# A change to a kernel

A Trainium2 kernel in Tile. Each change is traced through the code before it is run; then its result is given, and at the end why.

## The inputs

From the reference program:

~~~python
kernel_name = 'mk_recurrent_d1_jaxref_r4_cca3bb'
_drawn_inputs = setup_inputs
def setup_inputs(seed: int=0):
    np.random.seed(seed)
    _w = jnp.asarray
    def _L0_attn_setup():
        import jax, jax.numpy as jnp
        import numpy as np
        BATCH, SEQ, D_MODEL, N_HEADS, D_HEAD = (2, 512, 512, 16, 128)
        ATTN_SCALE = np.sqrt(D_HEAD).astype(np.float32)
        IGNORE = jnp.float32(-100000.0)
        key = jax.random.key(seed)
        ks = jax.random.split(key, 5)
        init = 1.0 / np.sqrt(D_MODEL)
        return {'x': jax.random.normal(ks[0], (BATCH, SEQ, D_MODEL), jnp.float32), 'W_Q': jax.random.normal(ks[1], (N_HEADS, D_MODEL, D_HEAD), jnp.float32) * init, 'W_K': jax.random.normal(ks[2], (N_HEADS, D_MODEL, D_HEAD), jnp.float32) * init, 'W_V': jax.random.normal(ks[3], (N_HEADS, D_MODEL, D_HEAD), jnp.float32) * init, 'W_O': jax.random.normal(ks[4], (N_HEADS, D_HEAD, D_MODEL), jnp.float32) * init, 'b_Q': jnp.zeros((N_HEADS, D_HEAD), jnp.float32), 'b_K': jnp.zeros((N_HEADS, D_HEAD), jnp.float32), 'b_V': jnp.zeros((N_HEADS, D_HEAD), jnp.float32), 'b_O': jnp.zeros((D_MODEL,), jnp.float32)}
    _L0_attn_in = _L0_attn_setup()
    def _L0_ffn_setup():
        import jax, jax.numpy as jnp
        import numpy as np
        HIDDEN = 512
        INTER = 1408
        B, S = (2, 512)
        def _ternary(key, shape):
            return jax.random.randint(key, shape, -1, 2).astype(jnp.float32)
        key = jax.random.key(seed)
        ks = jax.random.split(key, 7)
        x = jax.random.normal(ks[0], (B, S, HIDDEN), dtype=jnp.float32)
        gate_w = _ternary(ks[1], (INTER, HIDDEN))
        up_w = _ternary(ks[2], (INTER, HIDDEN))
        down_w = _ternary(ks[3], (HIDDEN, INTER))
        gate_s = jax.random.uniform(ks[4], (INTER,), minval=0.01, maxval=0.1, dtype=jnp.float32)
        up_s = jax.random.uniform(ks[5], (INTER,), minval=0.01, maxval=0.1, dtype=jnp.float32)
        down_s = jax.random.uniform(ks[6], (HIDDEN,), minval=0.01, maxval=0.1, dtype=jnp.float32)
        return {'x': x, 'gate_w': gate_w, 'up_w': up_w, 'down_w': down_w, 'gate_s': gate_s, 'up_s': up_s, 'down_s': down_s}
    _L0_ffn_in = _L0_ffn_setup()
    _d = {'L0_attn_x': _L0_attn_in['x'], 'L0_attn_W_Q': _L0_attn_in['W_Q'], 'L0_attn_W_K': _L0_attn_in['W_K'], 'L0_attn_W_V': _L0_attn_in['W_V'], 'L0_attn_W_O': _L0_attn_in['W_O'], 'L0_attn_b_Q': _L0_attn_in['b_Q'], 'L0_attn_b_K': _L0_attn_in['b_K'], 'L0_attn_b_V': _L0_attn_in['b_V'], 'L0_attn_b_O': _L0_attn_in['b_O'], 'L0_ffn_gate_w': _L0_ffn_in['gate_w'], 'L0_ffn_up_w': _L0_ffn_in['up_w'], 'L0_ffn_down_w': _L0_ffn_in['down_w'], 'L0_ffn_gate_s': _L0_ffn_in['gate_s'], 'L0_ffn_up_s': _L0_ffn_in['up_s'], 'L0_ffn_down_s': _L0_ffn_in['down_s']}
    _x0 = _d['L0_attn_x']
    _d['L0_attn_x'] = jax.random.normal(jax.random.fold_in(jax.random.key(seed), 1), (4, 512, 512), dtype=_x0.dtype)
    del _x0
    return _d
def setup_inputs(seed=0):
    import zlib
    import numpy as np
    out = dict(_drawn_inputs(seed))
    spreads = {'L0_attn_b_Q': (0.0, 0.315),
     'L0_attn_b_K': (0.0, 0.8),
     'L0_attn_b_V': (0.0, 0.1),
     'L0_attn_b_O': (0.0, 0.1)}
    factors = {}
    for name, (base, spread) in spreads.items():
        noise = np.random.default_rng([zlib.crc32(name.encode()), seed]).standard_normal(out[name].shape)
        drawn = base * np.exp(spread * noise) if base else spread * noise
        out[name] = jnp.asarray(drawn.astype(out[name].dtype))
    for name, factor in factors.items():
        out[name] = (out[name] * factor).astype(out[name].dtype)
    return out
~~~

## The kernel

This version passes the check below.

~~~python
import math
from contextlib import ExitStack
import concourse.bass as bass
import concourse.tile as tile
from concourse import mybir
from concourse.bass import ts
from concourse.masks import make_causal_mask, make_identity
from concourse._compat import with_exitstack
F32 = mybir.dt.float32
F32R = mybir.dt.float32r
I32 = mybir.dt.int32
AF = mybir.ActivationFunctionType
ALU = mybir.AluOpType
AX = mybir.AxisListType
PSUM = bass.MemoryType.PSUM
P = 128
HG = 2
IGNORE = -100000.0
EPS = 1e-5
BIG = 3.0e38
WARM = 20
LINGER = 8
LOW_BITS = (1 << 12) - 1
class Split:
    def __init__(self, hi, lo):
        self.hi, self.lo = hi, lo
    def __getitem__(self, at):
        return Split(self.hi[at], self.lo[at])
    @property
    def hi32(self):
        return self.hi.bitcast(F32)
@with_exitstack
def kernel_body(
    ctx: ExitStack,
    tc: tile.TileContext,
    x: bass.AP,
    w_q: bass.AP,
    w_k: bass.AP,
    w_v: bass.AP,
    w_o: bass.AP,
    consts: bass.AP,
    b_o: bass.AP,
    gate_w: bass.AP,
    up_w: bass.AP,
    down_w: bass.AP,
    down_s: bass.AP,
    out: bass.AP,
):
    nc = tc.nc
    B, S, D = x.shape
    H, E = w_o.shape[0], w_o.shape[1]
    NF = gate_w.shape[0]
    ND = D // P
    NT = S // P
    NG = H // HG
    SCALE = 1.0 / math.sqrt(E)
    const = ctx.enter_context(tc.tile_pool(name="const", bufs=1))
    keep = ctx.enter_context(tc.tile_pool(name="keep", bufs=1))
    dram = ctx.enter_context(tc.tile_pool(name="dram", bufs=1, space=bass.MemoryType.DRAM))
    xnT = [
        Split(
            keep.tile([P, ND, S], F32R, name=f"xh{b}", tag=f"xh{b}"),
            keep.tile([P, ND, S], F32R, name=f"xl{b}", tag=f"xl{b}"),
        )
        for b in range(B)
    ]
    acc_d = [
        [dram.tile([P, D], F32, name=f"acc{b}_{t}", tag=f"acc{b}_{t}") for t in range(NT)]
        for b in range(B)
    ]
    def mm3(ps, a, b, first, last):
        nc.tensor.matmul(ps, a.hi, b.lo, start=first, stop=False)
        nc.tensor.matmul(ps, a.hi, b.hi, start=False, stop=False)
        nc.tensor.matmul(ps, a.lo, b.hi, start=False, stop=last)
    def mm3_all(ps, pairs):
        todo = [
            (getattr(a, i), getattr(b, k))
            for i, k in (("hi", "hi"), ("lo", "hi"), ("hi", "lo"))
            for a, b in pairs
        ]
        for n, (l, r) in enumerate(todo):
            nc.tensor.matmul(ps, l, r, start=n == 0, stop=n == len(todo) - 1)
            if side:
                side.pop(0)()
    side = []
    with ExitStack() as at:
        lnp = at.enter_context(tc.tile_pool(name="lnp", bufs=NT))
        small = at.enter_context(tc.tile_pool(name="small", bufs=8))
        rawp = at.enter_context(tc.tile_pool(name="rawp", bufs=4))
        wqkp = at.enter_context(tc.tile_pool(name="wqkp", bufs=2))
        wvop = at.enter_context(tc.tile_pool(name="wvop", bufs=1))
        qkp = at.enter_context(tc.tile_pool(name="qkp", bufs=1))
        vp = at.enter_context(tc.tile_pool(name="vp", bufs=2 * NT))
        pp = at.enter_context(tc.tile_pool(name="pp", bufs=1))
        zp = at.enter_context(tc.tile_pool(name="zp", bufs=HG + 1))
        ap = at.enter_context(tc.tile_pool(name="ap", bufs=4))
        ps_st = at.enter_context(tc.tile_pool(name="ps_st", bufs=3, space=PSUM))
        ps_mm = at.enter_context(tc.tile_pool(name="ps_mm", bufs=5, space=PSUM))
        x_in = {}
        def load_x(b, t):
            xt = lnp.tile([P, D], F32, name="xt", tag="xt")
            nc.sync.dma_start(out=xt, in_=x[b, ts(t, P), :])
            x_in[b, t] = xt
        ident = const.tile([P, P], F32, name="ident")
        mask = const.tile([P, S], F32, name="mask")
        eps = const.tile([P, 1], F32, name="eps")
        def load_const(src, shape, name):
            t = const.tile(shape, F32, name=name)
            nc.gpsimd.dma_start(out=t, in_=src)
            return t
        load_on = [nc.sync]
        def stage(src, name):
            r = rawp.tile([P, D], F32, name=name, tag="raw")
            load_on[0].dma_start(out=r, in_=src)
            return r
        def split_w(dst, raw, on=nc.gpsimd):
            nc.scalar.copy(dst.hi, raw)
            on.tensor_tensor(dst.lo, raw, dst.hi32, ALU.subtract)
        def flat(s):
            return Split(s.hi.rearrange("p c e -> p (c e)"), s.lo.rearrange("p c e -> p (c e)"))
        def weight(pool, shape, name, tag):
            return Split(
                pool.tile(shape, F32R, name=name + "h", tag=tag + "h"),
                pool.tile(shape, F32R, name=name + "l", tag=tag + "l"),
            )
        wq, wk, wv, wo = {}, {}, {}, {}
        pending = []
        def split_pending(n, on=nc.gpsimd):
            for due, dst, raw in [p for p in pending if p[0] <= n]:
                split_w(dst, raw, on)
            pending[:] = [p for p in pending if p[0] > n]
        def prepare(due, dst, src, name):
            pending.append((due, dst, stage(src, name)))
        def prepare_qk(h, due, due_k=None):
            for d, src, n, when in ((wq, w_q, "wq", due), (wk, w_k, "wk", due_k or due)):
                d[h] = weight(wqkp, [P, ND, E], f"{n}{h}", n)
                prepare(when, flat(d[h]), src[h].rearrange("p c e -> p (c e)"), f"{n}r{h}")
        def prepare_v(g, due):
            wv[g] = weight(wvop, [P, ND, HG * E], f"wv{g}", "wv")
            half = ND // 2
            for i in range(2):
                c = slice(i * half, (i + 1) * half)
                src = w_v[g][:, c, :].rearrange("p c e -> p (c e)")
                prepare(due, flat(wv[g][:, c, :]), src, f"wvr{g}_{i}")
        def prepare_o(g, due):
            wo[g] = weight(wvop, [P, HG, D], f"wo{g}", "wo")
            for i in range(HG):
                prepare(due, wo[g][:, i, :], w_o[g * HG + i], f"wor{g}_{i}")
        xn_of, lo_of = {}, {}
        mv_of, ln_of = {}, {}
        def ln_stats(b, tt):
            mv = small.tile([P, len(tt), 2], F32, name="mv")
            for k, t in enumerate(tt):
                st = small.tile([P, 6], F32, name="st")
                nc.vector.bn_stats(out=st, in_=x_in[b, t])
                nc.vector.bn_aggr(out=mv[:, k, :], in_=st)
            mv_of[b, tuple(tt)] = mv
        def ln_sd(b, tt):
            mv = mv_of.pop((b, tuple(tt)))
            sd = small.tile([P, len(tt)], F32, name="sd")
            nc.scalar.activation(sd, mv[:, :, 1], AF.Sqrt, bias=eps)
            for k, t in enumerate(tt):
                ln_of[b, t] = mv[:, k, :], sd[:, k : k + 1]
        def table(func):
            nc.scalar.activation(small.tile([P, 1], F32, name="junk"), eps, func)
        def warm_up(n=WARM):
            junk = ps_st.tile([P, NT, P], F32, name="warm", tag="st")
            for k in range(n):
                nc.tensor.transpose(junk[:, k % NT, :], ident, ident)
        def ln_normalize(b, t):
            xt = x_in.pop((b, t))
            mv, sd = ln_of.pop((b, t))
            rstd = small.tile([P, 1], F32, name="rstd")
            nc.vector.reciprocal(rstd, sd)
            xn = lnp.tile([P, D], F32, name="xn")
            nc.vector.tensor_scalar(xn, xt, mv[:, 0:1], rstd, ALU.subtract, ALU.mult)
            xn_of[b, t] = xn
        def ln_transpose(b, t):
            for step in ln_transposes(b, t):
                step()
        def ln_transposes(b, t):
            xn = xn_of.pop((b, t))
            pool, tag = ((ps_st, "st"), (ps_mm, "mm"))[t % 2]
            to = xnT[b][:, :, ts(t, P)]
            tr = []
            def step(c):
                if c == 0:
                    tr.append(pool.tile([P, ND, P], F32, name="tr", tag=tag))
                nc.tensor.transpose(tr[0][:, c, :], xn[:, ts(c, P)], ident)
                if c == ND - 1:
                    nc.scalar.copy(to.hi, tr[0])
                    lo_of[b, t] = lambda: nc.vector.tensor_tensor(
                        to.lo, tr[0], to.hi32, ALU.subtract
                    )
            return [lambda c=c: step(c) for c in range(ND)]
        def ln_low(b, t):
            lo_of.pop((b, t))()
        v_of = {}
        def project_v(g, b, t):
            ps = ps_mm.tile([P, HG * E], F32, name="psv", tag="mm")
            mm3_all(ps, [(xnT[b][:, c, ts(t, P)], wv[g][:, c, :]) for c in range(ND)])
            v = weight(vp, [P, HG * E], f"v{g}_{b}_{t}", "v")
            nc.scalar.copy(v.hi, ps)
            nc.vector.tensor_tensor(v.lo, ps, v.hi32, ALU.subtract)
            v_of.setdefault((g, b), []).append(v)
        def project(b, h, w, bias, name, parts=1):
            both = qkp.tile([P, 2, S], F32R, name=name, tag=name)
            q = Split(both[:, 0, :], both[:, 1, :])
            q.both = both
            for k in range(parts):
                at_ = ts(k, S // parts)
                ps = ps_mm.tile([P, S // parts], F32, name="ps" + name, tag="mm")
                mm3_all(ps, [(w[:, c, :], xnT[b][:, c, at_]) for c in range(ND)])
                yield
                nc.scalar.activation(q.hi[:, at_], ps, AF.Identity, bias=bias[:, h : h + 1])
                nc.vector.scalar_tensor_tensor(
                    q.lo[:, at_], ps, bias[:, h : h + 1], q.hi32[:, at_], ALU.add, ALU.subtract
                )
            yield q
        PACK = ((3,), (2,), (1, 0))
        Q = 32
        NQ = P // Q
        NS = NT * (NT + 1) // 2
        row = [t * (t + 1) // 2 * P for t in range(NT)]
        slot = [j * NT - j * (j - 1) // 2 for j in range(NT)]
        def softmax(qT, kT, between):
            p = pp.tile([P, NS * P], F32, name="p", tag="p")
            of = [p[:, row[t] : row[t] + (t + 1) * P] for t in range(NT)]
            nmax = {}
            for pack in PACK:
                sc = ps_st.tile([P, S], F32, name="sc", tag="st")
                at_ = 0
                where = {}
                for t in pack:
                    n = (t + 1) * P
                    where[t] = sc[:, at_ : at_ + n]
                    if t > 0:
                        mm3(where[t], qT[:, ts(t, P)], kT[:, :n], True, True)
                    at_ += n
                if 0 in pack:
                    two = sc[:, at_ - P : at_ + P]
                    nc.tensor.matmul(two, qT.hi[:, :P], kT.both[:, :, :P], start=True, stop=False)
                    nc.tensor.matmul(where[0], qT.lo[:, :P], kT.hi[:, :P], start=False, stop=True)
                for t in pack:
                    n = (t + 1) * P
                    add = mask[:, S - n :]
                    if t == 0:
                        add = small.tile([P, P], F32, name="add", bufs=1)
                        nc.vector.tensor_tensor(add, two[:, P:], mask[:, S - P :], ALU.add)
                    nmax[t] = small.tile([P, 1], F32, name="nmax", bufs=8)
                    nc.vector.tensor_tensor_reduce(
                        out=of[t],
                        in0=where[t],
                        in1=add,
                        scale=-SCALE,
                        scalar=BIG,
                        op0=ALU.add,
                        op1=ALU.min,
                        accum_out=nmax[t],
                    )
            for pack in PACK:
                for t in pack:
                    tot = small.tile([P, 1], F32, name="tot", bufs=8)
                    rtot = small.tile([P, 1], F32, name="rtot", bufs=8)
                    nc.scalar.activation(
                        of[t], of[t], AF.Exp, bias=nmax[t], scale=-1.0, accum_out=tot
                    )
                    nc.vector.reciprocal(rtot, tot)
                    if between:
                        between.pop(0)()
                    nc.gpsimd.tensor_scalar(of[t], of[t], rtot, 1.0, ALU.mult, ALU.mult)
            return of
        def turn_p(of):
            sq = pp.tile([P, NQ, NS, Q], F32, name="sq", tag="sq")
            for pack in PACK:
                for t in pack:
                    for j in range(0, t + 1, 2):
                        n = min(2, t + 1 - j)
                        s0 = slot[j] + t - j
                        step = slot[j + 1] + t - j - 1 - s0 if n > 1 else 1
                        src = of[t][:, j * P : (j + n) * P]
                        dst = sq[:, :, s0 : s0 + (n - 1) * step + 1 : step, :]
                        nc.vector.transpose(
                            dst.rearrange("p a s i -> p s a i"),
                            src.rearrange("p (s a i) -> p s a i", s=n, i=Q),
                        )
            by_query = dram.tile([NQ, Q, NQ, NS * Q], F32, name="turn", tag="turn", bufs=2)
            nc.sync.dma_start(
                out=by_query.rearrange("b j a s -> (b j) (a s)"),
                in_=sq.rearrange("p a s i -> p (a s i)"),
            )
            raw = pp.tile([P, NQ, NS * Q], F32, name="ptr", tag="ptr", bufs=2)
            for a in range(NQ):
                nc.sync.dma_start(
                    out=raw[ts(a, Q)], in_=by_query[:, :, a, :].rearrange("b j s -> j b s")
                )
            return raw
        def p_split():
            both = pp.tile([P, 2, NS, P], F32R, name="pt", tag="pt")
            pt = Split(both[:, 0], both[:, 1])
            pt.both = both
            return pt
        def split_p(raw, shared):
            pt = p_split()
            half = NQ // 2
            for k in range(0, NQ, half):
                src = raw[:, k : k + half].rearrange("p b (s i) -> p b s i", i=Q)
                def dst(part):
                    return part[:, :, k * Q : (k + half) * Q].rearrange(
                        "p s (b i) -> p b s i", i=Q
                    )
                nc.scalar.copy(dst(pt.hi), src)
                on = nc.gpsimd if shared and k == 0 else nc.vector
                on.tensor_tensor(dst(pt.lo), src, dst(pt.hi32), ALU.subtract)
            return pt
        def transpose_p(of):
            pt = p_split()
            pairs = [(j, t) for j in range(NT) for t in range(j, NT)]
            for s0 in range(0, NS, NT):
                n = min(NT, NS - s0)
                tr = ps_st.tile([P, n, P], F32, name="trp", tag="st")
                for k in range(n):
                    j, t = pairs[s0 + k]
                    nc.tensor.transpose(tr[:, k, :], of[t][:, ts(j, P)], ident)
                to = pt[:, s0 : s0 + n, :]
                nc.scalar.copy(to.hi, tr)
                nc.vector.tensor_tensor(to.lo, tr, to.hi32, ALU.subtract)
            return pt
        def attend(h, pt, vs, joined):
            z = ps_mm.tile([P, NT, P], F32, name="z", tag="mm")
            last = NT - 1
            e = ts(h % HG, E)
            s_ = slot[last]
            todo = []
            for part, other in (("hi", "hi"), ("lo", "hi"), ("hi", "lo")):
                for j in range(last) if joined else (0, last, *range(1, last)):
                    v = getattr(vs[j], part)[:, e]
                    p_ = getattr(pt, other)[:, slot[j] : slot[j] + NT - j, :]
                    todo.append((z[:, j:, :], v, p_))
            for k, (o, v, p_) in enumerate(todo):
                nc.tensor.matmul(o, v, p_, start=k == 0, stop=k == len(todo) - 1)
            if joined:
                z2 = ps_mm.tile([P, 2, P], F32, name="z2", tag="mm")
                nc.tensor.matmul(z2, vs[last].hi[:, e], pt.both[:, :, s_, :], start=True, stop=False)
                nc.tensor.matmul(
                    z2[:, 0], vs[last].lo[:, e], pt.hi[:, s_, :], start=False, stop=True
                )
            zT = weight(zp, [P, NT, P], f"z{h}", "z")
            bias = bv_sb[:, h : h + 1]
            def leave(at_, src):
                nc.scalar.activation(zT.hi[:, at_], src, AF.Identity, bias=bias)
                nc.vector.scalar_tensor_tensor(
                    zT.lo[:, at_], src, bias, zT.hi32[:, at_], ALU.add, ALU.subtract
                )
            if not joined:
                leave(slice(0, NT), z)
                return zT
            leave(slice(0, last), z[:, :last])
            rest = small.tile([P, 2, P], F32, name="rest", bufs=1)
            nc.scalar.copy(rest, z2)
            nc.vector.tensor_tensor(rest[:, 0], rest[:, 0], rest[:, 1], ALU.add)
            nc.vector.tensor_tensor(rest[:, 1], z[:, last], rest[:, 0], ALU.add)
            leave(last, rest[:, 1])
            return zT
        acc_in = {}
        def load_acc(g, b, t, a=None):
            if g > 0:
                if a is None:
                    a = ap.tile([P, D], F32, name="a", tag="a")
                nc.scalar.dma_start(out=a, in_=acc_d[b][t])
                acc_in[b, t] = a
        def project_out(g, b, t, zTs):
            ps = ps_mm.tile([P, D], F32, name="pso", tag="mm")
            for i in range(HG):
                mm3(ps, zTs[i][:, t, :], wo[g][:, i, :], i == 0, i == HG - 1)
            if g == 0:
                a = ap.tile([P, D], F32, name="a", tag="a")
                nc.vector.tensor_tensor(a, ps, bo_bc, ALU.add)
            else:
                a = acc_in.pop((b, t))
                nc.vector.tensor_tensor(a, ps, a, ALU.add)
            nc.sync.dma_start(out=acc_d[b][t], in_=a)
        def small_const():
            t = const.tile([P, 3 * H + 2 * NF], F32, name="consts")
            nc.scalar.dma_start(out=t, in_=consts)
            parts, at_ = [], 0
            for n in (H, H, H, NF, NF):
                parts.append(t[:, at_ : at_ + n])
                at_ += n
            return parts
        n_ffn = 3 * NF
        bits = const.tile([P, D], I32, name="bits")
        looks, looking = list(range(n_ffn)), []
        def load_look():
            if looks:
                k = looks.pop(0)
                src = (gate_w, up_w, down_w)[k % 3][k // 3]
                if k % 3 < 2:
                    src = src.rearrange("p c i -> p (c i)")
                raw = lnp.tile([P, D], F32, name=f"look{k}", tag="xt")
                nc.scalar.dma_start(out=raw, in_=src)
                looking.append(raw)
        def look():
            if looking:
                raw = looking.pop(0)
                nc.vector.tensor_tensor(bits, bits, raw.bitcast(I32), ALU.bitwise_or)
        def low_bits():
            nc.vector.tensor_single_scalar(bits, bits, LOW_BITS, ALU.bitwise_and)
            low = const.tile([P, 1], F32, name="low")
            nc.vector.tensor_reduce(low, bits, AX.X, ALU.max)
            return low
        def any_of(low):
            tot = ps_mm.tile([1, 1], F32, name="lows", tag="mm")
            nc.tensor.matmul(tot, low, ones, start=True, stop=True)
            got = const.tile([1, 1], I32, name="inexact")
            nc.vector.tensor_copy(got, tot)
            return got
        with tc.manual_schedule():
            nc.gpsimd.memset(eps, EPS)
            load_x(0, 0)
            load_x(0, 1)
            prepare_qk(0, -4, -3)
            load_x(0, 2)
            load_x(0, 3)
            prepare_v(0, -2)
            bq_sb, bk_sb, bv_sb, gs_sb, us_sb = small_const()
            table(AF.Sqrt)
            make_identity(nc, ident)
            warm_up()
            nc.gpsimd.memset(bits, 0)
            ones = const.tile([P, 1], F32, name="ones")
            nc.gpsimd.memset(ones, 1.0)
            nc.gpsimd.memset(mask, 0.0)
            make_causal_mask(nc, mask[:, S - P :], mask_val=IGNORE / SCALE)
            for t in range(2):
                ln_stats(0, [t])
                ln_sd(0, [t])
            ln_normalize(0, 0)
            ln_normalize(0, 1)
            split_pending(-4)
            ln_transpose(0, 0)
            ln_transpose(0, 1)
            split_pending(-3)
            ln_stats(0, [2, 3])
            ln_low(0, 0)
            ln_low(0, 1)
            ln_sd(0, [2, 3])
            table(AF.Exp)
            ln_normalize(0, 2)
            ln_normalize(0, 3)
            split_pending(-2, nc.vector)
            prepare_qk(1, -1)
            q_of = project(0, 0, wq[0], bq_sb, "q", 2)
            k_of = project(0, 0, wk[0], bk_sb, "k", 2)
            next(q_of)
            next(k_of)
            ln_transpose(0, 2)
            ln_transpose(0, 3)
            ln_low(0, 2)
            ln_low(0, 3)
            project_v(0, 0, 0)
            next(q_of)
            next(k_of)
            qT = next(q_of)
            kT = next(k_of)
            split_pending(-1)
            for t in range(NT):
                load_x(1, t)
            bo_bc = load_const(b_o.broadcast_to([P, D]), [P, D], "bo_bc")
            ds_bc = load_const(down_s.broadcast_to([P, D]), [P, D], "ds_bc")
            load_on[0] = nc.scalar
            heads = [(g, b, i) for g in range(NG) for b in range(B) for i in range(HG)]
            zs = {}
            inexact, before, raw = None, None, None
            def attend_last(before, pt):
                g, b, i = before
                joined = B * HG < heads.index(before) < len(heads) - 3
                zs.setdefault((g, b), []).append(attend(g * HG + i, pt, v_of[g, b], joined))
            for n, (g, b, i) in enumerate(heads):
                h = g * HG + i
                nxt = heads[n + 1] if n + 1 < len(heads) else None
                gb = g * B + b
                prev = divmod(gb - 1, B) if gb > 0 else None
                ln_next = g == 0 and i == 0 and b + 1 < B
                ln_b = None
                if g == 0 and (b, i) == (0, 0):
                    ln_b = 1
                if g == 0 and i == HG - 1 and b + 2 < B:
                    ln_b = b + 2
                def fill(ks):
                    for t in ks:
                        if i == 0 and not (n == 0 and t == 0):
                            project_v(g, b, t)
                        if i == HG - 1 and prev is not None:
                            project_out(*prev, t, zs[prev])
                early = n < HG * HG or nxt is None
                if n == 1:
                    pt = split_p(raw, B * HG < n < len(heads) - 2)
                norms = [lambda t=t: ln_normalize(b + 1, t) for t in range(NT)] if ln_next else []
                of = softmax(qT, kT, norms if n > 0 else [])
                if n > 1 and early:
                    pt = split_p(raw, B * HG < n < len(heads) - 2)
                look()
                half = NT // 2 if nxt is not None else NT - 1
                fill(range(0, half))
                if nxt is not None:
                    raw_next = turn_p(of)
                if not early:
                    pt = split_p(raw, B * HG < n < len(heads) - 2)
                split_pending(n)
                if prev is not None:
                    cut = NT // 2 if n + HG < len(heads) else NT - 1
                    for t in range(cut) if i == 0 else range(cut, NT):
                        load_acc(*prev, t)
                if nxt is None:
                    for k, tag in enumerate(("wvh", "wvl")):
                        two = wvop.tile([P, 2, D], F32, name=f"a_last{k}", tag=tag)
                        for t in range(2):
                            load_acc(g, b, 2 * k + t, two[:, t, :])
                per_g = B * HG
                if (b, i) == (0, HG - 1):
                    prepare_o(g, n + 1)
                if g + 1 < NG:
                    if (b, i) == (1, HG - 1):
                        prepare_qk((g + 1) * HG, (g + 1) * per_g - 2)
                    if (b, i) == (2, HG - 1):
                        prepare_v(g + 1, (g + 1) * per_g - 1)
                    if (b, i) == (B - 1, 0):
                        prepare_qk((g + 1) * HG + 1, (g + 1) * per_g - 1)
                if g > 0:
                    load_look()
                if nxt is not None:
                    if ln_b is not None and n != 1:
                        ln_stats(ln_b, range(NT))
                    nh = nxt[0] * HG + nxt[2]
                    *_, qT = project(nxt[1], nh, wq[nh], bq_sb, "q")
                    if n == 0:
                        ln_sd(ln_b, range(NT))
                        table(AF.Exp)
                    while norms:
                        norms.pop(0)()
                if nxt is not None:
                    *_, kT = project(nxt[1], nh, wk[nh], bk_sb, "k")
                    raw = raw_next
                if before is not None:
                    attend_last(before, pt)
                if n == 1:
                    ln_stats(ln_b, range(NT))
                if ln_b is not None and n > 0:
                    ln_sd(ln_b, range(NT))
                    table(AF.Exp)
                if ln_next:
                    for t in range(NT):
                        side.extend(ln_transposes(b + 1, t))
                        side.append(lambda t=t: ln_low(b + 1, t))
                    fill(range(half, NT))
                    while side:
                        side.pop(0)()
                    if b + 2 < B:
                        for t in range(NT):
                            load_x(b + 2, t)
                if nxt is None:
                    pt = transpose_p(of)
                if not ln_next:
                    fill(range(half, NT))
                before = g, b, i
                if n == len(heads) - 4:
                    assert not looks and not looking
                    low = low_bits()
                if n == len(heads) - 3:
                    inexact = any_of(low)
            last = (NG - 1, B - 1)
            zs[last].append(attend(H - 1, pt, v_of[last], False))
            for t in range(NT):
                project_out(*last, t, zs[last])
            warm_up(LINGER)
    def ffn(exact):
        with ExitStack() as ff:
            fraw = None if exact else ff.enter_context(tc.tile_pool(name="fraw", bufs=2))
            fw = ff.enter_context(tc.tile_pool(name="fw", bufs=6 if exact else 2))
            wdp = ff.enter_context(tc.tile_pool(name="wdp", bufs=1))
            hp = ff.enter_context(tc.tile_pool(name="hp", bufs=NF + 1))
            fp = ff.enter_context(tc.tile_pool(name="fp", bufs=2))
            fa = ff.enter_context(tc.tile_pool(name="fa", bufs=NT if exact else 2))
            ps_g = ff.enter_context(tc.tile_pool(name="ps_g", bufs=2, space=PSUM))
            ps_d = ff.enter_context(tc.tile_pool(name="ps_d", bufs=2, space=PSUM))
            def fsplit(pool, shape, name, tag):
                return Split(
                    pool.tile(shape, F32R, name=name + "h", tag=tag + "h"),
                    pool.tile(shape, F32R, name=name + "l", tag=tag + "l"),
                )
            def fweight(pool, src, name, tag):
                hi = pool.tile([P, D], F32R, name=name + "h", tag=tag + "h")
                if exact:
                    nc.gpsimd.dma_start(out=hi, in_=src)
                    return Split(hi, None)
                lo = pool.tile([P, D], F32R, name=name + "l", tag=tag + "l")
                raw = fraw.tile([P, D], F32, name="r" + name, tag="fraw")
                nc.sync.dma_start(out=raw, in_=src)
                nc.scalar.copy(hi, raw)
                nc.vector.tensor_tensor(lo, raw, hi.bitcast(F32), ALU.subtract)
                return Split(hi, lo)
            def mm(ps, acts, w, weights_stay, first, last):
                pairs = [(acts.lo, w.hi), (acts.hi, w.hi)]
                if not exact:
                    pairs.append((acts.hi, w.lo))
                for k, (a, b) in enumerate(pairs):
                    l, r = (b, a) if weights_stay else (a, b)
                    nc.tensor.matmul(
                        ps, l, r, start=first and k == 0, stop=last and k == len(pairs) - 1
                    )
            wd, hid = {}, {}
            def gate_up(b, f):
                ps = {}
                ws = {}
                for n, src in (("g", gate_w), ("u", up_w)):
                    ws[n] = fweight(fw, src[f].rearrange("p c i -> p (c i)"), f"w{n}{f}", "w" + n)
                if b == 0 and f >= NF // 2:
                    for k in range(2 * (f - NF // 2), min(NF, 2 * (f - NF // 2 + 1))):
                        wd[k] = fweight(wdp, down_w[k], f"wd{k}", f"wd{k}")
                for n in "gu":
                    ps[n] = ps_g.tile([P, S], F32, name="p" + n, tag="p" + n)
                    w = Split(ws[n].hi.rearrange("p (c i) -> p c i", i=P),
                              None if exact else ws[n].lo.rearrange("p (c i) -> p c i", i=P))
                    for c in range(ND):
                        mm(ps[n], xnT[b][:, c, :],
                           Split(w.hi[:, c, :], None if exact else w.lo[:, c, :]),
                           True, c == 0, c == ND - 1)
                sg = fp.tile([P, S], F32, name="sg")
                nc.scalar.activation(sg, ps["g"], AF.Silu, scale=gs_sb[:, f : f + 1])
                hd = fp.tile([P, S], F32, name="hd")
                nc.vector.scalar_tensor_tensor(
                    hd, ps["u"], us_sb[:, f : f + 1], sg, ALU.mult, ALU.mult
                )
                s = fsplit(hp, [P, S], f"h{f}", "h")
                nc.scalar.copy(s.hi, hd)
                nc.vector.tensor_tensor(s.lo, hd, s.hi32, ALU.subtract)
                hid.setdefault(b, []).append(s)
            tail_in = {}
            def load_tail(b, tt):
                for t in tt:
                    a = fa.tile([P, D], F32, name="fa")
                    nc.sync.dma_start(out=a, in_=acc_d[b][t])
                    xt = fa.tile([P, D], F32, name="fx")
                    nc.sync.dma_start(out=xt, in_=x[b, ts(t, P), :])
                    tail_in[b, t] = a, xt
            def down(b, t, parts=1):
                if not exact:
                    load_tail(b, [t])
                a, xt = tail_in.pop((b, t))
                o = fp.tile([P, D], F32, name="o")
                for k in range(parts):
                    c = ts(k, D // parts)
                    pd = ps_d.tile([P, D // parts], F32, name="pd")
                    for f in range(NF):
                        w = Split(wd[f].hi[:, c], None if exact else wd[f].lo[:, c])
                        mm(pd, hid[b][f][:, ts(t, P)], w, False, f == 0, f == NF - 1)
                    nc.vector.tensor_tensor(o[:, c], pd, ds_bc[:, c], ALU.mult)
                    nc.scalar.activation(o[:, c], o[:, c], AF.Silu)
                    nc.vector.tensor_tensor(o[:, c], o[:, c], a[:, c], ALU.mult)
                    nc.vector.tensor_tensor(o[:, c], o[:, c], xt[:, c], ALU.add)
                    nc.sync.dma_start(out=out[b, ts(t, P), c], in_=o[:, c])
            with tc.manual_schedule():
                for b in range(B):
                    for f in range(NF):
                        gate_up(b, f)
                        if f == 0 and b > 0:
                            for t in range(NT):
                                down(b - 1, t)
                    if exact:
                        load_tail(b, range(NT))
                for t in range(NT):
                    down(B - 1, t, 2 if t == NT - 1 else 1)
    flag = nc.values_load(inexact, min_val=0, max_val=P * LOW_BITS)
    with tc.If(flag == 0) as cond:
        ffn(True)
    with cond.Else():
        ffn(False)
def kernel(**inputs):
    import numpy as np
    import concourse.bacc as bacc
    from concourse.bass_utils import run_bass_kernel_spmd
    a = {k: np.asarray(v) for k, v in inputs.items()}
    x = a["L0_attn_x"]
    H, D, E = a["L0_attn_W_Q"].shape
    F = a["L0_ffn_gate_w"].shape[0]
    ND, NF = D // P, F // P
    def by_head(w):
        return w.reshape(H, ND, P, E).transpose(0, 2, 1, 3)
    def by_chunk(w):
        return w.reshape(NF, P, ND, P).transpose(0, 3, 2, 1)
    laid = {
        "x": x,
        "w_q": by_head(a["L0_attn_W_Q"]),
        "w_k": by_head(a["L0_attn_W_K"]),
        "w_v": a["L0_attn_W_V"]
        .reshape(H // HG, HG, ND, P, E)
        .transpose(0, 3, 2, 1, 4)
        .reshape(H // HG, P, ND, HG * E),
        "w_o": a["L0_attn_W_O"],
        "consts": np.concatenate(
            [
                a["L0_attn_b_Q"].T,
                a["L0_attn_b_K"].T,
                a["L0_attn_b_V"].T,
                a["L0_ffn_gate_s"].reshape(NF, P).T,
                a["L0_ffn_up_s"].reshape(NF, P).T,
            ],
            axis=1,
        ),
        "b_o": a["L0_attn_b_O"].reshape(1, D),
        "gate_w": by_chunk(a["L0_ffn_gate_w"]),
        "up_w": by_chunk(a["L0_ffn_up_w"]),
        "down_w": a["L0_ffn_down_w"].T.reshape(NF, P, D),
        "down_s": a["L0_ffn_down_s"].reshape(1, D),
    }
    nc = bacc.Bacc("TRN2", target_bir_lowering=False, num_devices=1)
    arrays, args = {}, []
    for name, v in laid.items():
        v = np.ascontiguousarray(v)
        arrays[f"in_{name}"] = v
        args.append(
            nc.dram_tensor(f"in_{name}", v.shape, mybir.dt.from_np(v.dtype), kind="ExternalInput").ap()
        )
    args.append(nc.dram_tensor("out_0", x.shape, F32, kind="ExternalOutput").ap())
    with tile.TileContext(nc) as tc:
        kernel_body(tc, *args)
    r = run_bass_kernel_spmd(nc, [arrays], core_ids=[0])
    return r.results[0]["out_0"]
~~~

## The check

Each version is built for the chip and then run in the instruction-level simulator with its race detector on. The run must end, and the outputs must be finite and agree with the reference within bounds. A version can fail by a data race, a semaphore race, a deadlock, NaN or inf, wrong values, a read of memory that it has not written, or a refusal by the build. The simulator fills memory that was never written with NaN and refuses most reads of bytes that still belong to an earlier tile. Tile gives a tile its slot at its first write; tiles of one tag take their slots in the order in which the code first writes them, while other ready work may be reordered; a deadlock over slots is found when the kernel is built. The race detector takes semaphore waits and drains, with what follows from them, as order. Queue order serves between TensorE's matmuls and transposes, except in the row-tile case below; on another engine it does not order a compute instruction's write after an earlier compute instruction's read, whatever the distance. It also counts as data races, when nothing orders them, two engines on one PSUM bank and 32-partition quadrant, reads included; two matmuls from different row tiles of one tiling mode into one bank and quadrant; and two Pool instructions in which different Q7 cores both read or both write the same 16 partitions, the cores being counted from each operand's start partition. A wait on an engine's compute instruction covers its earlier compute instructions. Most reads of SBUF or PSUM bytes last written under another tensor's name are refused, padding included.

## Change 1, to the kernel above

~~~diff
--- before.py
+++ after.py
@@ -113,9 +113,9 @@
             r = rawp.tile([P, D], F32, name=name, tag="raw")
             load_on[0].dma_start(out=r, in_=src)
             return r
-        def split_w(dst, raw, on=nc.gpsimd):
+        def split_w(dst, raw):
             nc.scalar.copy(dst.hi, raw)
-            on.tensor_tensor(dst.lo, raw, dst.hi32, ALU.subtract)
+            return lambda on: on.tensor_tensor(dst.lo, raw, dst.hi32, ALU.subtract)
         def flat(s):
             return Split(s.hi.rearrange("p c e -> p (c e)"), s.lo.rearrange("p c e -> p (c e)"))
         def weight(pool, shape, name, tag):
@@ -126,9 +126,13 @@
         wq, wk, wv, wo = {}, {}, {}, {}
         pending = []
         def split_pending(n, on=nc.gpsimd):
+            lows = []
             for due, dst, raw in [p for p in pending if p[0] <= n]:
-                split_w(dst, raw, on)
+                lows.append(split_w(dst, raw))
+                if on is not None:
+                    lows[-1](on)
             pending[:] = [p for p in pending if p[0] > n]
+            return lows
         def prepare(due, dst, src, name):
             pending.append((due, dst, stage(src, name)))
         def prepare_qk(h, due, due_k=None):
@@ -148,13 +152,18 @@
                 prepare(due, wo[g][:, i, :], w_o[g * HG + i], f"wor{g}_{i}")
         xn_of, lo_of = {}, {}
         mv_of, ln_of = {}, {}
-        def ln_stats(b, tt):
-            mv = small.tile([P, len(tt), 2], F32, name="mv")
-            for k, t in enumerate(tt):
+        def ln_stats(b, tt, only=None, mv=None):
+            todo = list(enumerate(tt))
+            if only is not None:
+                todo = todo[:only] if mv is None else todo[only:]
+            if mv is None:
+                mv = small.tile([P, len(tt), 2], F32, name="mv")
+            for k, t in todo:
                 st = small.tile([P, 6], F32, name="st")
                 nc.vector.bn_stats(out=st, in_=x_in[b, t])
                 nc.vector.bn_aggr(out=mv[:, k, :], in_=st)
             mv_of[b, tuple(tt)] = mv
+            return mv
         def ln_sd(b, tt):
             mv = mv_of.pop((b, tuple(tt)))
             sd = small.tile([P, len(tt)], F32, name="sd")
@@ -235,7 +244,7 @@
                     n = (t + 1) * P
                     where[t] = sc[:, at_ : at_ + n]
                     if t > 0:
-                        mm3(where[t], qT[:, ts(t, P)], kT[:, :n], True, True)
+                        mm3_all(where[t], [(qT[:, ts(t, P)], kT[:, :n])])
                     at_ += n
                 if 0 in pack:
                     two = sc[:, at_ - P : at_ + P]
@@ -266,7 +275,7 @@
                         of[t], of[t], AF.Exp, bias=nmax[t], scale=-1.0, accum_out=tot
                     )
                     nc.vector.reciprocal(rtot, tot)
-                    if between:
+                    if len(between) > NT // 2:
                         between.pop(0)()
                     nc.gpsimd.tensor_scalar(of[t], of[t], rtot, 1.0, ALU.mult, ALU.mult)
             return of
@@ -441,14 +450,17 @@
             ln_transpose(0, 0)
             ln_transpose(0, 1)
             split_pending(-3)
-            ln_stats(0, [2, 3])
+            wv_lows = split_pending(-2, None)
+            mv = ln_stats(0, [2, 3], 1)
             ln_low(0, 0)
             ln_low(0, 1)
+            ln_stats(0, [2, 3], 1, mv)
             ln_sd(0, [2, 3])
             table(AF.Exp)
             ln_normalize(0, 2)
             ln_normalize(0, 3)
-            split_pending(-2, nc.vector)
+            for low in wv_lows:
+                low(nc.vector)
             prepare_qk(1, -1)
             q_of = project(0, 0, wq[0], bq_sb, "q", 2)
             k_of = project(0, 0, wk[0], bk_sb, "k", 2)
@@ -466,6 +478,7 @@
             split_pending(-1)
             for t in range(NT):
                 load_x(1, t)
+            mv = ln_stats(1, range(NT), 1)
             bo_bc = load_const(b_o.broadcast_to([P, D]), [P, D], "bo_bc")
             ds_bc = load_const(down_s.broadcast_to([P, D]), [P, D], "ds_bc")
             load_on[0] = nc.scalar
@@ -500,6 +513,9 @@
                 of = softmax(qT, kT, norms if n > 0 else [])
                 if n > 1 and early:
                     pt = split_p(raw, B * HG < n < len(heads) - 2)
+                if n > 0:
+                    while norms:
+                        norms.pop(0)()
                 look()
                 half = NT // 2 if nxt is not None else NT - 1
                 fill(range(0, half))
@@ -507,7 +523,8 @@
                     raw_next = turn_p(of)
                 if not early:
                     pt = split_p(raw, B * HG < n < len(heads) - 2)
-                split_pending(n)
+                if n != HG:
+                    split_pending(n)
                 if prev is not None:
                     cut = NT // 2 if n + HG < len(heads) else NT - 1
                     for t in range(cut) if i == 0 else range(cut, NT):
@@ -530,7 +547,9 @@
                 if g > 0:
                     load_look()
                 if nxt is not None:
-                    if ln_b is not None and n != 1:
+                    if n == 0:
+                        ln_stats(ln_b, range(NT), 1, mv)
+                    elif ln_b is not None and n != 1:
                         ln_stats(ln_b, range(NT))
                     nh = nxt[0] * HG + nxt[2]
                     *_, qT = project(nxt[1], nh, wq[nh], bq_sb, "q")
@@ -550,10 +569,12 @@
                     ln_sd(ln_b, range(NT))
                     table(AF.Exp)
                 if ln_next:
+                    side.extend([lambda: None] * (2 * ND))
                     for t in range(NT):
                         side.extend(ln_transposes(b + 1, t))
                         side.append(lambda t=t: ln_low(b + 1, t))
                     fill(range(half, NT))
+                    split_pending(n)
                     while side:
                         side.pop(0)()
                     if b + 2 < B:
~~~

### Trace

1. The diff, in order.
   - `split_w` drops `on`, copies hi on ScalarE and returns a lambda for the low part.
   - `split_pending` accepts `on=None`, collects the lambdas in `lows` and returns them (tags "raw", "wvh"/"wvl", "woh"/"wol").
   - `ln_stats` can be run in two parts over one `mv` tile (`small`, tags "mv", "st").
   - `softmax`: `mm3` becomes `mm3_all` for t > 0 (`ps_st`, tag "st").
   - `softmax`: `between` is popped only while its length exceeds 2.
   - Prologue: wv hi copies move ahead of `ln_low`, the stats of tiles 2 and 3 are split, and the wv lows run later on VectorE.
   - Stats of x[1, 0] move before the head loop.
   - For n > 0, `norms` is drained after `softmax`.
   - `split_pending(n)` is skipped at n == HG == 2 and called again inside `ln_next`.
   - At n == 0, `ln_stats` finishes with `mv`.
   - `side` gains 2*ND = 8 no-op entries.

2. `split_w` and `split_pending`. `dst` and `raw` are arguments of each `split_w` call, so a returned lambda keeps its own pair; the late-binding question closes there. With the default `on`, `lows[-1](on)` runs immediately after the hi copy, the old order. With `on=None` at -2, `pending` holds the two wv halves: qk went at -4 and -3. Both are removed from `pending`, and `wv_lows` has two entries, each called once with `nc.vector`. No low part is lost or doubled.

3. Can the deferred wv lows deadlock on raw slots? `rawp` has 4 slots, filled by wq0, wk0 and the two wv halves. The next raw tiles come from `prepare_qk(1, -1)`, written after `low(nc.vector)` in the code. Every reader of the four slots therefore precedes the fifth tile. The wv hi copies on ScalarE wait only for DMAs into first-use slots. First reader of `wv[0].lo` is `project_v(0, 0, 0)`, after both lows. Closed.

4. `ln_stats(0, [2, 3], 1)`: `mv` is None, `todo[:1]` = (0, 2), and `mv[:, 0, :]` is written. The second call has `todo[1:]` = (1, 3) and writes `mv[:, 1, :]`. Then `ln_sd(0, [2, 3])` reads `mv[:, :, 1]`, both written. The key `(0, (2, 3))` is set twice to the same tile and popped once.

5. Batch 1. After `load_x(1, t)`, the call with `only=1` writes `mv[:, 0, :]` from `x_in[1, 0]`, which exists. The xt slots come from x[0, t], whose last readers were `ln_normalize(0, 2)` and `(0, 3)`, earlier. At n = 0, `ln_b = 1`, and `ln_stats(ln_b, range(NT), 1, mv)` writes columns 1, 2, 3. Is outer `mv` rebound in between? `ln_sd` and `ln_normalize` bind their own local `mv`, and nothing in the n = 0 body before that call assigns it, so it is the right tile. The tag "mv" sees six tiles in all (two singles, one pair, batches 1, 2, 3) with 8 slots, so none is reused. "st" sees 16 tiles over 8 slots, each read by the very next `bn_aggr`. `ln_sd(1, range(NT))` finds key `(1, (0, 1, 2, 3))`, all columns written.
   At n = 1 the `elif` is false and the later `if n == 1` call handles batch 2; at n = 3 the `elif` handles batch 3, loaded at the end of n = 2.

6. `mm3_all(where[t], [(qT..., kT...)])`. `todo` has 3 pairs: hi·hi with start, lo·hi, hi·lo with stop. These are the same three products in another order. In pack (1, 0), where[1] occupies columns 0:256 and completes; then `two` = columns 256:512 starts with `start=True`. By the Trainium skill's PSUM page, a start clears the written bits of the whole bank, not the data, and no later matmul accumulates on where[1]. The group for where[0] then accumulates lo·hi onto the bits that `two` set. Correct.
   `mm3_all` also pops `side`. Is `side` non-empty in `softmax`? It is filled only under `ln_next`, and `while side` empties it in the same iteration. In `softmax` the list is empty, so no transpose slips in. `mm3` remains defined for `project_out`.

7. Norms. At n = 2, `norms` has 4 entries. Over the four exponentials the test sees lengths 4, 3, 2, 2, so two are popped. The new loop pops the other two after `softmax`. All four xn tiles exist before `ln_transposes(b + 1, t)` runs `xn_of.pop`. At n = 0, `softmax` receives `[]`, `len([]) > 2` is false, and the guard `n > 0` keeps the list until after `ln_sd`, where the old `while norms` drains it. This matters, since `ln_of[1, t]` does not exist earlier. For n = 2 `ln_of[2, t]` comes from the end of n = 1. At odd n the list is empty.
   Slots for "xn": 4, and batch b's xn tiles were last read by transposes issued earlier: in the prologue for batch 0, and by the end of the earlier `while side` for the others. Closed.

8. The moved `split_pending`. What is due at n = 2? `prepare_o(0, 2)` from n = 1 gives two wo halves. The first call is skipped and the one inside `ln_next` runs, as (g, b, i) = (0, 1, 0) gives `ln_next` true. Who reads `wo[0]` first? `project_out(*prev, ...)` needs i == HG - 1 and prev not None: n = 1 has gb = 0, so the first is n = 3. The split is written before. Does any n = 2 step need another due item? wq[1] and wk[1] for `project` were split at -1.
   Raw slots: at n = 2 nothing is prepared; the next is `prepare_qk(2, 6)` at n = 3, after the wo lows. At n = 5 two wv halves make 4 live; n = 6 splits qk first, then prepares two more, unchanged. The extra calls at n = 0 and n = 4 find nothing due. At n = 10 `n != HG` holds and `wo[1]` is split at the old place.

9. The no-op entries. ND = 4, so 8 no-ops plus 4*(4 + 1) = 20 entries, 28 in all. `fill(range(2, 4))` issues two `project_v` of 12 matmuls: 24 pops, hence 8 no-ops and 16 real entries: t = 0, 1, 2 complete and the first transpose of t = 3. That one opens a `ps_mm` tile ("mm"); `split_pending(n)` then runs, touching only SBUF; the remaining 4 entries are drained by `while side`. Can the open tile block? `ps_mm` has 5 slots, and the wo split takes no PSUM. Does a transpose share a bank with the open psv group? Two live tiles have separate slots, so its start bit cannot clear the other's. Each `ln_low` entry follows the step that sets `lo_of`. The lambdas capture t by default, and b is unchanged before the drain.
   `xnT[b + 1]` is first read by `project` in the following iteration.

10. Engine legality. The wv lows on VectorE read two SBUF tiles from partition 0; the wo lows on GpSimd touch only SBUF; both forms existed before. No tile is added beyond old shapes and tags, so space does not grow. New orders across engines are dependencies on tiles, which Tile turns into semaphores.

11. Weighing. No fault was found on any traced path. The riskiest new access is `wo[0]` written late at n = 2, closed by `project_out` first running at n = 3 under `if i == HG - 1 and prev is not None`. Next is the partial `mv` of batch 1, closed by the `todo[1:]` call ahead of `ln_sd(ln_b, range(NT))`. The forecast is a pass, with slight rounding differences from the product order.

Verdict before the run: it passes the check (chance of passing: 95 in 100).

### Result

The version passed the check. It also gave the right result on a Trainium2 chip.

## Why change 1 passed

A near version read memory that it had not written, or went out of bounds:

~~~text
RuntimeError: Attempt to read data for sbuf tensor wo0l_643 (id: 131) accessed memory that's uninitialized
~~~

From that version to this one:

~~~diff
--- before.py
+++ after.py
@@ -524,5 +524,5 @@
                 if not early:
                     pt = split_p(raw, B * HG < n < len(heads) - 2)
-                if n != HG + 1:
+                if n != HG:
                     split_pending(n)
                 if prev is not None:
@@ -537,5 +537,5 @@
                 per_g = B * HG
                 if (b, i) == (0, HG - 1):
-                    prepare_o(g, n + 1 if g > 0 else n + 2)
+                    prepare_o(g, n + 1)
                 if g + 1 < NG:
                     if (b, i) == (1, HG - 1):
~~~

The place where it could most easily have broken is the split of `wo[0]`. Its raw halves are prepared at n = 1 with `prepare_o(g, n + 1)`, so they fall due at 2. The change skips the usual call at n = 2 through `if n != HG:`, but the `split_pending(n)` added under `if ln_next:` runs there, since n = 2 is (0, 1, 0). The first reader is `project_out(*prev, t, zs[prev])` in `fill(range(0, half))` at n = 3, which comes after that split.

The near version gives the halves due 3 through `n + 2`. Both calls reachable at n = 2 then find nothing due. At n = 3 `fill` runs before the usual call, that call is skipped by `n != HG + 1`, and `ln_next` is false because i is 1. So `project_out` reads `wo[0]` before any write. Its `mm3` begins with `a.hi, b.lo`, and the message names `wo0l_643`, the low half, which matches.

The later due number is enough by itself: even an unskipped call at n = 3 stands after `fill`. The skip only delays the write further (each hunk alone: not run). The rule that written bytes must precede the read comes from the check and the message; the order comes from the code.

The trace in hindsight. Step 8 decided it: it fixed the due number at 2, found the extra call inside `ln_next`, and placed the first `project_out` at n = 3. Recounted, its other numbers hold: four live raw tiles after n = 5, and nothing due at the extra calls of n = 0 and n = 4. Step 9 also holds: 8 + 20 = 28 entries, 24 pops, 4 left. 

The result settles the doubts about the deferred wv lows, the split statistics and the reordered score products: no slot deadlock, no unwritten read, values within bounds. The chip's correct result is a separate run and agrees.

To carry over. When a deferred weight split is moved within a software-pipelined loop, check its due number against every remaining split call and against the first reader's place inside its iteration, since a split in the same iteration may still come after the read.
